# A change to a kernel

A Trainium2 kernel in Tile for eight cores. Each change is traced through the code before it is run; then its result is given, and at the end why.

## The inputs

From the reference program:

~~~python
kernel_name = 'mk_sandwich_d1_jaxref_r8_d74506'
~~~

The reference program's inputs, by name, type and shape, before any split over the cores:

~~~text
L0_attn_x: bfloat16 [16, 256, 128]
L0_attn_w_qkv: bfloat16 [384, 128]
L0_attn_b_qkv: bfloat16 [384]
L0_attn_w_o: bfloat16 [128, 128]
L0_attn_b_o: bfloat16 [128]
L0_ffn_Wqkv: bfloat16 [384, 128]
L0_ffn_bqkv: bfloat16 [384]
L0_ffn_Wo: bfloat16 [128, 128]
L0_ffn_bo: bfloat16 [128]
L0_ffn_g1: bfloat16 [128]
L0_ffn_be1: bfloat16 [128]
L0_ffn_g2: bfloat16 [128]
L0_ffn_be2: bfloat16 [128]
L0_ffn_Wg: bfloat16 [8, 128]
L0_ffn_W1: bfloat16 [8, 128, 512]
L0_ffn_b1: bfloat16 [8, 512]
L0_ffn_W2: bfloat16 [8, 512, 128]
L0_ffn_b2: bfloat16 [8, 128]
~~~

## The kernel

This version passes the check below. Lines that stand in the diff are not repeated here, as marked.

~~~python
from contextlib import ExitStack
import ml_dtypes
import numpy as np
import concourse.bass as bass
import concourse.tile as tile
from concourse import mybir
from concourse.kernels.custom_comms.mesh import tile_mesh_allgather_device, tile_mesh_alltoall_device
F32 = mybir.dt.float32
BF16 = mybir.dt.bfloat16
F16 = mybir.dt.float16
ALU = mybir.AluOpType
AF = mybir.ActivationFunctionType
AX = mybir.AxisListType
EPS = 1e-5
GROUPS = [list(range(8))]
LN_EXP_SET = 6
CAP = 64
def input_shard_spec():
    return {"L0_attn_x": (("core_a", "core_b", "hbm"), None, None)}
def _consts():
    p = np.arange(128)
    eye = np.eye(128)
    pos = p % 8
    bf = np.zeros((128, 7, 128), np.float32)
    bf[:, 0] = eye
    bf[:, 1] = eye - 1.0 / 128
    bf[:, 2] = p[:, None] < p[None, :]
    bf[:, 3] = 1.0
    for r in range(8):
        bf[r, 4] = pos == r
        bf[r, 5] = -30000.0 * (pos != r)
# ... lines 32 to 38 stand in the diff
        f32[:, 128 + k] = (p % 32) // 8 == k
        f32[:, 132 + k] = p + 128 * k
    f32[:, 136:152] = np.tile(float(CAP) * np.arange(8), 2)[None, :]
    f32[:, 152:168] = np.tile(8.0 - np.arange(8), 2)[None, :]
    h = np.zeros((128, 512 + 256), np.float16)
    h[:, :512] = np.arange(512)[None, :]
    h[:, 512:640] = eye
    h[:, 640:768] = 1.0
    return bf.astype(ml_dtypes.bfloat16), f32, h
def kernel(tc: tile.TileContext, ins: dict, outs: list) -> None:
    nc = tc.nc
    out = outs[0]
    x = ins["L0_attn_x"]
    cb_np, cf_np, ch_np = _consts()
    cb_d = nc.inline_tensor(cb_np, name="cb")
    cf_d = nc.inline_tensor(cf_np, name="cf")
    ch_d = nc.inline_tensor(ch_np, name="ch")
    V, A, G, T = nc.vector, nc.scalar, nc.gpsimd, nc.tensor
    with (
        tc.tile_pool(name="const", bufs=1) as cp,
        tc.tile_pool(name="work", bufs=1) as wk,
        tc.tile_pool(name="rot", bufs=3) as rot,
        tc.tile_pool(name="psa", bufs=2, space=bass.MemoryType.PSUM) as psa,
        tc.tile_pool(name="psp", bufs=1, space=bass.MemoryType.PSUM) as psp,
        ExitStack() as st1,
    ):
        A.add_instruction(
            mybir.InstLoadActFuncSet(
                name=nc.get_next_instruction_name(), engine=mybir.EngineType.Activation,
                act_func_set_id=LN_EXP_SET, ins=[], outs=[],
            )
        )
        psb = st1.enter_context(tc.tile_pool(name="psb", bufs=2, space=bass.MemoryType.PSUM))
        def acc(dt=F32, n=512):
            return psa.tile([128, n], dt, name="acc", tag="acc")
        def bank(which, dt=F32, n=512):
            return psp.tile([128, n], dt, name=which, tag=which)
        def wt(shape, dt, name):
            return wk.tile(shape, dt, name=name)
        x0 = wt([128, 4, 128], BF16, "x0")
        for s in range(2):
            (nc.sync, nc.scalar)[s].dma_start(
                out=x0[64 * s : 64 * s + 64, :, :].rearrange("p b d -> p (b d)"),
                in_=x[s].rearrange("(n b) d -> n (b d)", b=4),
            )
        cb = cp.tile([128, cb_np.shape[1]], BF16, name="cb")
# ... lines 85 to 90 stand in the diff
        nc.sync.dma_start(out=brow[0:3, :], in_=ins["L0_attn_b_qkv"][:].rearrange("(t p) -> t p", p=128))
        cf = cp.tile([128, cf_np.shape[1]], F32, name="cf")
        G.dma_start(out=cf[:], in_=cf_d[:, :])
        wo1 = cp.tile([128, 128], BF16, name="wo1")
        nc.sync.dma_start(out=wo1[:], in_=ins["L0_attn_w_o"][:, :])
        nc.sync.dma_start(out=cb[:, 256:], in_=cb_d[:, 256:])
        nc.sync.dma_start(out=brow[3:6, :], in_=ins["L0_ffn_bqkv"][:].rearrange("(t p) -> t p", p=128))
        for k, nm in enumerate(("L0_attn_b_o", "L0_ffn_bo", "L0_ffn_g1", "L0_ffn_be1")):
            nc.sync.dma_start(out=brow[6 + k : 7 + k, :], in_=ins[nm][:].unsqueeze(0))
        wq2 = cp.tile([128, 3, 128], BF16, name="wq2")
        nc.sync.dma_start(out=wq2[:], in_=ins["L0_ffn_Wqkv"][:, :].rearrange("(t p) d -> p t d", p=128))
        wo2 = cp.tile([128, 128], BF16, name="wo2")
        nc.sync.dma_start(out=wo2[:], in_=ins["L0_ffn_Wo"][:, :])
        wg = cp.tile([8, 128], BF16, name="wg")
        nc.sync.dma_start(out=wg[:], in_=ins["L0_ffn_Wg"][:, :])
        gb = cp.tile([128, 4, 128], BF16, name="gb")
        for k, nm in enumerate(("L0_ffn_g1", "L0_ffn_be1", "L0_ffn_g2", "L0_ffn_be2")):
            nc.sync.dma_start(out=gb[:, k, :], in_=ins[nm][:].partition_broadcast(128))
        ch = cp.tile([128, ch_np.shape[1]], F16, name="ch")
        nc.sync.dma_start(out=ch[:], in_=ch_d[:, :])
        iota, ident16, ones16 = ch[:, 0:512], ch[:, 512:640], ch[:, 640:768]
        b1p = cp.tile([128, 4, 128], BF16, name="b1p")
        G.memset(b1p[:], 0.0)
        nc.sync.dma_start(out=b1p[0:8, :, :], in_=ins["L0_ffn_b1"][:, :].rearrange("(k e) (c f) -> (e c) k f", e=2, c=4))
        b2b = cp.tile([128, 4, 128], BF16, name="b2b")
        b2v = ins["L0_ffn_b2"][:, :].rearrange("(k e) d -> e k d", e=2)
        for e in range(2):
            nc.sync.dma_start(out=b2b[64 * e : 64 * e + 64, :, :], in_=b2v[e].partition_broadcast(64))
        w1 = cp.tile([128, 8, 512], BF16, name="w1")
        nc.sync.dma_start(out=w1[:], in_=ins["L0_ffn_W1"][:, :, :].rearrange("e d f -> d e f"))
        w2 = cp.tile([128, 32, 128], BF16, name="w2")
# ... lines 122 to 139 stand in the diff
            )
        a32 = wt([128, 4, 128], F32, "a32")
        a16 = wt([128, 4, 128], BF16, "a16")
        alo = wt([128, 4, 128], BF16, "alo")
        mv, rs = stats(x0, 4, "ln0")
        for b in range(4):
            norm(V, a16[:, b, :], x0[:, b, :], mv, rs, b)
        pt = acc(BF16, 1024)
        for b in range(4):
            T.transpose(pt[:, 128 * b : 128 * b + 128], a16[:, b, :], ident)
        aT = wt([128, 2, 4, 64], BF16, "aT")
        for s in range(2):
            (V.tensor_copy if s == 0 else A.copy)(
                out=aT[:, s], in_=pt[:, 0:512].rearrange("p (b s n) -> p s b n", b=4, s=2)[:, s],
            )
        aT = aT[:].rearrange("p s b t -> p (s b t)")
        def transpose_w(w, name):
            pt = acc(BF16, 1024)
            for t in range(3):
                T.transpose(pt[:, 128 * t : 128 * t + 128], w[:, t, :], ident)
            o = cp.tile([128, 3, 128], BF16, name=name)
            V.tensor_copy(out=o[:].rearrange("p t e -> p (t e)"), in_=pt[:, 0:384])
            return o
        wq1T = transpose_w(wq1, "wq1T")
        pb = acc(BF16, 1024)
        T.transpose(pb[:, 0:3], brow[0:3, :], ident[0:3, 0:3])
        bc1 = cp.tile([128, 3], F32, name="bc1")
        V.tensor_copy(out=bc1[:], in_=pb[:, 0:3])
        kT = wt([128, 512], BF16, "kT")
        qb = wt([128, 512], BF16, "qb")
        q4 = wt([128, 4, 512], BF16, "q4")
        vA = wt([128, 4, 16, 9], BF16, "vA")
        G.memset(vA[:, :, :, 8:9], 1.0)
        for s in range(2):
            cs = slice(256 * s, 256 * s + 256)
            pq = acc()
            T.matmul(pq[:, 0:256], lhsT=wq1T[:, 0, :], rhs=aT[:, cs], start=True, stop=True)
            pk = acc()
            T.matmul(pk[:, 0:256], lhsT=wq1T[:, 1, :], rhs=aT[:, cs], start=True, stop=True)
            V.tensor_scalar(out=qb[:, cs], in0=pq[:, 0:256], scalar1=bc1[:, 0:1], scalar2=None, op0=ALU.add)
            A.activation(out=kT[:, cs], in_=pk[:, 0:256], func=AF.Identity, bias=bc1[:, 1:2])
            for k in range(4):
                V.tensor_scalar(out=q4[:, k, cs], in0=qb[:, cs], scalar1=cf[:, 128 + k : 129 + k], scalar2=None, op0=ALU.mult)
            pv = acc()
            for m in range(2):
# ... lines 185 to 279 stand in the diff
                tc, x1[:].rearrange("p b d -> p (b d)"), x1s[:].rearrange("p b d -> p (b d)"),
# ... lines 281 to 328 stand in the diff
            q2 = wt([128, 4, 256], BF16, "q2%d" % g)
            G.memset(q2[:], 0.0)
            v2 = wt([128, 2, 4, 33], BF16, "v2%d" % g)
# ... lines 332 to 339 stand in the diff
            c32 = wt([128, 2, 128], F32, N("c32"))
            clo = wt([128, 2, 128], BF16, N("clo"))
            for b in range(2):
                norm(V, c16[:, b, :], x1[:, b, :], mv, rs, b)
# ... lines 344 to 446 stand in the diff
            for b in range(2):
# ... lines 448 to 460 stand in the diff
            DT = wt([128, 4, 256], BF16, N("DT"))
# ... lines 462 to 471 stand in the diff
                    for c in range(4):
                        o = 256 * e2 + 64 * c
                        T.matmul(
# ... lines 475 to 505 stand in the diff
            for b in range(2):
                V.tensor_scalar(out=z4[:, b, :], in0=z4[:, b, :], scalar1=mv[:, b, 0:1], scalar2=None, op0=ALU.subtract)
            fin = wt([128, 2, 128], BF16, N("fin"))
            for b in range(2):
                V.scalar_tensor_tensor(out=fin[:, b, :], in0=z4[:, b, :], scalar=rs[:, b : b + 1], in1=x1[:, b, :], op0=ALU.mult, op1=ALU.add)
            return fin
        def gather(g, fin):
            al = wt([128, 8, 256], BF16, "al%d" % g)
            tile_mesh_allgather_device(tc, al[:], fin[:].rearrange("p b d -> p (b d)"), "R p f -> S p R f", replica_groups=GROUPS)
# ... lines 515 to 523 stand in the diff
~~~

## The check

Each version is built for the chip and then run in the instruction-level simulator with its race detector on. The run must end, and the outputs must be finite and agree with the reference within bounds. A version can fail by a data race, a semaphore race, a deadlock, NaN or inf, wrong values, a read of memory that it has not written, or a refusal by the build. The simulator fills memory that was never written with NaN and refuses most reads of bytes that still belong to an earlier tile. Tile gives a tile its slot at its first write; tiles of one tag take their slots in the order in which the code first writes them, while other ready work may be reordered; a deadlock over slots is found when the kernel is built.

## Change 1, to the kernel above

~~~diff
--- before.py
+++ after.py
@@ -32,7 +32,9 @@
     blk = np.zeros((128, 8, 64), np.float32)
     for r in range(8):
         blk[r, r] = 1.0
-    bf = np.concatenate([bf.reshape(128, -1), blk.reshape(128, -1)], 1)
+    base = np.zeros((128, 2, 8), np.float32)
+    base[0] = float(CAP) * np.arange(8)
+    bf = np.concatenate([bf.reshape(128, -1), blk.reshape(128, -1), base.reshape(128, -1)], 1)
     f32 = np.zeros((128, 128 + 4 + 4 + 16 + 16), np.float32)
     f32[:, 0:128] = eye - 1.0 / 128
     for k in range(4):
@@ -85,6 +87,7 @@
         nc.sync.dma_start(out=cb[:, 0:256], in_=cb_d[:, 0:256])
         ident, cen, tri, ones_b, mskl, mskr = (cb[:, 128 * k : 128 * k + 128] for k in range(6))
         blk = cb[:, 896 : 896 + 512]
+        base16 = cb[:, 1408:1424]
         wq1 = cp.tile([128, 3, 128], BF16, name="wq1")
         nc.scalar.dma_start(out=wq1[:], in_=ins["L0_attn_w_qkv"][:, :].rearrange("(t p) d -> p t d", p=128))
         brow = cp.tile([12, 128], BF16, name="brow")
@@ -122,18 +125,23 @@
         nc.sync.dma_start(out=w2[:], in_=ins["L0_ffn_W2"][:, :, :].rearrange("e (c p) d -> p (e c) d", p=128))
         epsc = cp.tile([128, 1], F32, name="epsc")
         V.memset(epsc[:], EPS)
-        def stats(src, n, name):
+        def moments(src, n, name):
             st = wt([128, n, 6], F32, name + "_st")
             mv = wt([128, n, 2], F32, name + "_mv")
-            ln = wt([128, n], F32, name + "_ln")
-            rs = wt([128, n], F32, name + "_rs")
             for b in range(n):
                 V.bn_stats(out=st[:, b, :], in_=src[:, b, :])
             for b in range(n):
                 V.bn_aggr(out=mv[:, b, :], in_=st[:, b, :])
+            return mv
+        def rstd(mv, n, name):
+            ln = wt([128, n], F32, name + "_ln")
+            rs = wt([128, n], F32, name + "_rs")
             A.activation(out=ln[:], in_=mv[:, :, 1], func=AF.Ln, bias=epsc[:])
             A.activation(out=rs[:], in_=ln[:], func=AF.Exp, scale=-0.5)
-            return mv, rs
+            return rs
+        def stats(src, n, name):
+            mv = moments(src, n, name)
+            return mv, rstd(mv, n, name)
         def norm(eng, dst, src, mv, rs, b):
             eng.tensor_scalar(
                 out=dst, in0=src, scalar1=mv[:, b, 0:1], scalar2=rs[:, b : b + 1], op0=ALU.subtract, op1=ALU.mult
@@ -185,95 +193,78 @@
                 t = 2 * s + m
                 T.matmul(pv[:, 128 * m : 128 * m + 128], lhsT=aT[:, 128 * t : 128 * t + 128], rhs=wq1T[:, 2, :], start=True, stop=True)
             V.tensor_copy(out=vA[:, 2 * s : 2 * s + 2, :, 0:8], in_=pv[:, 0:256].rearrange("p (t h c) -> p t h c", t=2, h=16))
-        pb = acc(BF16, 1024)
-        T.transpose(pb[:, 0:12], brow[:], ident[0:12, 0:12])
-        bc = cp.tile([128, 12], F32, name="bc")
-        V.tensor_copy(out=bc[:, 0:10], in_=pb[:, 0:10])
-        bcb = cp.tile([128, 12], BF16, name="bcb")
-        V.tensor_copy(out=bcb[:, 0:10], in_=pb[:, 0:10])
-        pw = acc()
-        T.matmul(pw[:, 0:128], lhsT=wo1[:], rhs=cen, start=True, stop=True)
-        wo1T = cp.tile([128, 128], BF16, name="wo1T")
-        V.tensor_copy(out=wo1T[:], in_=pw[:, 0:128])
-        bo1p = cp.tile([128, 128], BF16, name="bo1p")
-        G.memset(bo1p[:], 0.0)
-        pw = acc()
-        T.matmul(pw[0:1, 0:128], lhsT=bcb[:, 2:3], rhs=wo1T[:], start=True, stop=False)
-        T.matmul(pw[0:1, 0:128], lhsT=bcb[:, 6:7], rhs=cen, start=False, stop=True)
-        V.tensor_copy(out=bo1p[0:1, :], in_=pw[0:1, 0:128])
         for b in range(4):
             norm(G, a32[:, b, :], x0[:, b, :], mv, rs, b)
             G.tensor_tensor(out=alo[:, b, :], in0=a32[:, b, :], in1=a16[:, b, :], op=ALU.subtract)
         SC1 = float(1.0 / np.sqrt(np.float32(128)))
         SC2 = float(1.0 / np.sqrt(32.0))
-        ahead = {}
-        def attention1(g):
-            hT = wt([128, 256], BF16, "hT%d" % g)
-            po = bank("po")
-            pov = po[:, 0:288].rearrange("p (h c) -> p h c", h=32)
-            pr = acc() if g == 0 else bank("pr")
+        sct = {}
+        steps = [(s, ip, m) for s in range(2) for ip in range(2) for m in range(2)]
+        def scores(n):
+            g, (s, ip, m) = n // 8, steps[n % 8]
+            sc = sct[n] = psb.tile([128, 1024], F32, name="sc", tag="big")
+            for i2 in range(2):
+                i = 2 * ip + i2
+                T.matmul(
+                    sc[:, 512 * i2 : 512 * i2 + 512].rearrange("p (j l) -> p j l", j=4),
+                    lhsT=kT[32 * i : 32 * i + 32, 256 * s + 128 * m : 256 * s + 128 * m + 128],
+                    rhs=q4[32 * i : 32 * i + 32, :, 256 * s + 128 * g : 256 * s + 128 * g + 128],
+                    start=True, stop=True, tile_position=(32 * i, 0),
+                )
+        hTs, pos = {}, {}
+        def heads(g, s):
+            po = pos.pop((g, s))
+            pov = po[:, 0:144].rearrange("p (h c) -> p h c", h=16)
+            rc = wt([128, 16], F32, "rc%d%d" % (g, s))
+            V.reciprocal(out=rc[:], in_=pov[:, :, 8])
+            hd = wt([128, 16, 8], BF16, "hd%d%d" % (g, s))
+            V.tensor_tensor(out=hd[:], in0=pov[:, :, 0:8], in1=rc[:].unsqueeze(2).to_broadcast([128, 16, 8]), op=ALU.mult)
+            pt = acc(BF16, 1024)
+            T.transpose(pt[:, 0:128], hd[:].rearrange("p h c -> p (h c)"), ident)
+            V.tensor_copy(
+                out=hTs[g][:].rearrange("p (b s n) -> p s b n", b=2, s=2)[:, s],
+                in_=pt[:, 0:128].rearrange("p (b n) -> p b n", b=2),
+            )
+        def step(n):
+            g, (s, ip, m) = n // 8, steps[n % 8]
+            if n % 8 == 0:
+                hTs[g] = wt([128, 256], BF16, "hT%d" % g)
+            if (ip, m) == (0, 0):
+                pos[g, s] = bank("po%d" % s)
+            e = rot.tile([128, 8, 128], BF16, name="ex", tag="ex")
+            A.activation(out=e[:].rearrange("p j l -> p (j l)"), in_=sct.pop(n)[:], func=AF.Exp, scale=SC1)
+            if n + 2 < 16:
+                scores(n + 2)
+            pov = pos[g, s][:, 0:144].rearrange("p (h c) -> p h c", h=16)
+            for ij in range(8):
+                h = 8 * ip + ij
+                T.matmul(
+                    pov[:, h, :], lhsT=e[:, ij, :], rhs=vA[:, 2 * s + m, h, :],
+                    start=(ip == 0 and m == 0 and ij == 0), stop=(m == 1), skip_group_check=True,
+                )
+        prs, x1ss, lns = {}, {}, {}
+        def residual(g):
+            pr = prs[g] = acc() if g == 0 else bank("po0")
             prv = pr[:, 0:256].rearrange("p (b d) -> p b d", b=2)
-            steps = [(s, ip, m) for s in range(2) for ip in range(2) for m in range(2)]
-            sct = {}
-            def scores(t):
-                s, ip, m = steps[t]
-                sc = sct[t] = psb.tile([128, 1024], F32, name="sc", tag="big")
-                for i2 in range(2):
-                    i = 2 * ip + i2
-                    T.matmul(
-                        sc[:, 512 * i2 : 512 * i2 + 512].rearrange("p (j l) -> p j l", j=4),
-                        lhsT=kT[32 * i : 32 * i + 32, 256 * s + 128 * m : 256 * s + 128 * m + 128],
-                        rhs=q4[32 * i : 32 * i + 32, :, 256 * s + 128 * g : 256 * s + 128 * g + 128],
-                        start=True, stop=True, tile_position=(32 * i, 0),
-                    )
-            if g == 0:
-                scores(0)
-                scores(1)
-            else:
-                sct.update(ahead)
-            for t, (s, ip, m) in enumerate(steps):
-                e = rot.tile([128, 8, 128], BF16, name="ex", tag="ex")
-                A.activation(out=e[:].rearrange("p j l -> p (j l)"), in_=sct[t][:], func=AF.Exp, scale=SC1)
-                if t + 2 < 8:
-                    scores(t + 2)
-                elif g == 0:
-                    g = 1
-                    sct, keep = {}, sct
-                    scores(t - 6)
-                    ahead.update(sct)
-                    g, sct = 0, keep
-                for ij in range(8):
-                    h = 8 * ip + ij
-                    T.matmul(
-                        pov[:, 16 * s + h, :], lhsT=e[:, ij, :], rhs=vA[:, 2 * s + m, h, :],
-                        start=(t == 0 and ij == 0), stop=(m == 1), skip_group_check=True,
-                    )
             for b in range(2):
                 T.matmul(prv[:, b, :], lhsT=ident, rhs=a16[:, 2 * g + b, :], start=(b == 0), stop=False, skip_group_check=True)
                 T.matmul(prv[:, b, :], lhsT=ident, rhs=alo[:, 2 * g + b, :], start=False, stop=False, skip_group_check=True)
                 T.matmul(prv[:, b, :], lhsT=ones_b, rhs=bo1p[:], start=False, stop=False, skip_group_check=True)
-            rc = wt([128, 32], F32, "rc%d" % g)
-            V.reciprocal(out=rc[:], in_=pov[:, :, 8])
-            hd = wt([128, 32, 8], BF16, "hd%d" % g)
-            V.tensor_tensor(out=hd[:], in0=pov[:, :, 0:8], in1=rc[:].unsqueeze(2).to_broadcast([128, 32, 8]), op=ALU.mult)
-            pt = acc(BF16, 1024)
-            for s in range(2):
-                T.transpose(pt[:, 128 * s : 128 * s + 128], hd[:, 16 * s : 16 * s + 16, :].rearrange("p h c -> p (h c)"), ident)
-            V.tensor_copy(
-                out=hT[:].rearrange("p (b s n) -> p s b n", b=2, s=2),
-                in_=pt[:, 0:256].rearrange("p (s b n) -> p s b n", s=2, b=2),
-            )
+        def project(g):
+            prv = prs[g][:, 0:256].rearrange("p (b d) -> p b d", b=2)
             for b in range(2):
                 T.matmul(
-                    prv[:, b, :], lhsT=hT[:, 128 * b : 128 * b + 128], rhs=wo1T[:], start=False, stop=True, skip_group_check=True
+                    prv[:, b, :], lhsT=hTs[g][:, 128 * b : 128 * b + 128], rhs=wo1T[:], start=False, stop=True, skip_group_check=True
                 )
-            mv, rs = stats(prv, 2, "ln1%d" % g)
-            x1s = wt([128, 2, 128], F32, "x1s%d" % g)
+            lns[g] = moments(prv, 2, "ln1%d" % g)
+        def finish1(g):
+            prv = prs[g][:, 0:256].rearrange("p (b d) -> p b d", b=2)
+            rs = rstd(lns[g], 2, "ln1%d" % g)
+            x1s = x1ss[g] = wt([128, 2, 128], F32, "x1s%d" % g)
             for b in range(2):
                 V.scalar_tensor_tensor(
                     out=x1s[:, b, :], in0=prv[:, b, :], scalar=rs[:, b : b + 1], in1=x0[:, 2 * g + b, :], op0=ALU.mult, op1=ALU.add
                 )
-            return x1s
         def exchange(g, x1s):
             x1 = wt([128, 2, 128], F32, "x1%d" % g)
             tile_mesh_alltoall_device(
@@ -281,48 +272,66 @@
                 pattern="R (s S a) f -> S (R s a) f", sizes={"S": 8, "R": 8, "s": 2, "a": 8}, replica_groups=GROUPS,
             )
             return x1
-        x1s0 = attention1(0)
-        x1_0 = exchange(0, x1s0)
-        wq2T = transpose_w(wq2, "wq2T")
-        pb = acc(BF16, 1024)
-        T.transpose(pb[:, 0:128], wo2[:], ident)
-        T.transpose(pb[:, 128:136], wg[:], ident[0:8, 0:8])
-        wo2T = cp.tile([128, 128], BF16, name="wo2T")
-        V.tensor_copy(out=wo2T[:], in_=pb[:, 0:128])
-        wgT = cp.tile([128, 8], BF16, name="wgT")
-        V.tensor_copy(out=wgT[:], in_=pb[:, 128:136])
-        bo2p = cp.tile([128, 128], BF16, name="bo2p")
+        def cpt(shape, dt, name):
+            return cp.tile(shape, dt, name=name)
+        bc, bcb = cpt([128, 12], F32, "bc"), cpt([128, 12], BF16, "bcb")
+        wo1T, wq2T, wo2T = cpt([128, 128], BF16, "wo1T"), cpt([128, 3, 128], BF16, "wq2T"), cpt([128, 128], BF16, "wo2T")
+        wgT, wgp, bo2c = cpt([128, 8], BF16, "wgT"), cpt([128, 8], F32, "wgp"), cpt([128, 1], F32, "bo2c")
+        bo1p, bo2p = cpt([128, 128], BF16, "bo1p"), cpt([128, 128], BF16, "bo2p")
+        gch, gcl, goh, gol = (cpt([128, 8], BF16, n) for n in ("gch", "gcl", "goh", "gol"))
+        colb, lc = cpt([128, 2, 128], BF16, "colb"), cpt([128, 8], F32, "lc")
+        G.memset(bo1p[:], 0.0)
         G.memset(bo2p[:], 0.0)
-        pw = acc()
-        T.matmul(pw[0:1, 0:128], lhsT=bcb[:, 5:6], rhs=wo2T[:], start=True, stop=False)
-        T.matmul(pw[0:1, 0:128], lhsT=bcb[:, 7:8], rhs=ident, start=False, stop=True)
-        V.tensor_copy(out=bo2p[0:1, :], in_=pw[0:1, 0:128])
-        wgp = cp.tile([128, 8], F32, name="wgp")
-        V.tensor_scalar(out=wgp[:], in0=wgT[:], scalar1=bc[:, 8:9], scalar2=None, op0=ALU.mult)
-        pw = acc()
-        T.matmul(pw[:, 0:8], lhsT=cf[:, 0:128], rhs=wgp[:], start=True, stop=True)
-        def split(src, name):
-            hi = cp.tile([128, 8], BF16, name=name + "h")
-            lo = cp.tile([128, 8], BF16, name=name + "l")
-            V.tensor_copy(out=hi[:], in_=src)
-            V.tensor_tensor(out=lo[:], in0=src, in1=hi[:], op=ALU.subtract)
-            return hi, lo
-        gch, gcl = split(pw[:, 0:8], "gc")
-        pw = acc()
-        T.matmul(pw[:, 0:8], lhsT=wo2[:], rhs=gch[:], start=True, stop=False)
-        T.matmul(pw[:, 0:8], lhsT=wo2[:], rhs=gcl[:], start=False, stop=True)
-        goh, gol = split(pw[:, 0:8], "go")
-        colb = cp.tile([128, 2, 128], BF16, name="colb")
-        pw = acc()
-        T.matmul(pw[:, 0:1], lhsT=wo2T[:], rhs=bcb[:, 5:6], start=True, stop=True)
-        bo2c = cp.tile([128, 1], F32, name="bo2c")
-        V.tensor_tensor(out=bo2c[:], in0=pw[:, 0:1], in1=bc[:, 7:8], op=ALU.add)
-        V.tensor_copy(out=colb[:, 0, :], in_=bo2c[:].to_broadcast([128, 128]))
-        V.tensor_copy(out=colb[:, 1, :], in_=bc[:, 9:10].to_broadcast([128, 128]))
-        pw = acc()
-        T.matmul(pw[:, 0:8], lhsT=colb[:, 1, :], rhs=wgT[:], start=True, stop=True)
-        lc = cp.tile([128, 2, 8], F32, name="lc")
-        V.tensor_copy(out=lc[:], in_=pw[:, 0:8].unsqueeze(1).to_broadcast([128, 2, 8]))
+        def prep():
+            pb = acc(BF16, 1024)
+            T.transpose(pb[:, 0:12], brow[:], ident[0:12, 0:12])
+            pw = acc()
+            T.matmul(pw[:, 0:128], lhsT=wo1[:], rhs=cen, start=True, stop=True)
+            V.tensor_copy(out=bc[:, 0:10], in_=pb[:, 0:10])
+            V.tensor_copy(out=bcb[:, 0:10], in_=pb[:, 0:10])
+            V.tensor_copy(out=wo1T[:], in_=pw[:, 0:128])
+            yield
+            pw = acc()
+            T.matmul(pw[0:1, 0:128], lhsT=bcb[:, 2:3], rhs=wo1T[:], start=True, stop=False)
+            T.matmul(pw[0:1, 0:128], lhsT=bcb[:, 6:7], rhs=cen, start=False, stop=True)
+            V.tensor_copy(out=bo1p[0:1, :], in_=pw[0:1, 0:128])
+            yield
+            pt = acc(BF16, 1024)
+            for t in range(3):
+                T.transpose(pt[:, 128 * t : 128 * t + 128], wq2[:, t, :], ident)
+            V.tensor_copy(out=wq2T[:].rearrange("p t e -> p (t e)"), in_=pt[:, 0:384])
+            yield
+            pb = acc(BF16, 1024)
+            T.transpose(pb[:, 0:128], wo2[:], ident)
+            T.transpose(pb[:, 128:136], wg[:], ident[0:8, 0:8])
+            V.tensor_copy(out=wo2T[:], in_=pb[:, 0:128])
+            V.tensor_copy(out=wgT[:], in_=pb[:, 128:136])
+            V.tensor_scalar(out=wgp[:], in0=wgT[:], scalar1=bc[:, 8:9], scalar2=None, op0=ALU.mult)
+            V.tensor_copy(out=colb[:, 1, :], in_=bc[:, 9:10].to_broadcast([128, 128]))
+            yield
+            pw = acc()
+            T.matmul(pw[:, 0:8], lhsT=cf[:, 0:128], rhs=wgp[:], start=True, stop=True)
+            V.tensor_copy(out=gch[:], in_=pw[:, 0:8])
+            V.tensor_tensor(out=gcl[:], in0=pw[:, 0:8], in1=gch[:], op=ALU.subtract)
+            yield
+            pw = acc()
+            T.matmul(pw[0:1, 0:128], lhsT=bcb[:, 5:6], rhs=wo2T[:], start=True, stop=False)
+            T.matmul(pw[0:1, 0:128], lhsT=bcb[:, 7:8], rhs=ident, start=False, stop=True)
+            V.tensor_copy(out=bo2p[0:1, :], in_=pw[0:1, 0:128])
+            pw = acc()
+            T.matmul(pw[:, 0:1], lhsT=wo2T[:], rhs=bcb[:, 5:6], start=True, stop=True)
+            V.tensor_tensor(out=bo2c[:], in0=pw[:, 0:1], in1=bc[:, 7:8], op=ALU.add)
+            V.tensor_copy(out=colb[:, 0, :], in_=bo2c[:].to_broadcast([128, 128]))
+            yield
+            pw = acc()
+            T.matmul(pw[:, 0:8], lhsT=wo2[:], rhs=gch[:], start=True, stop=False)
+            T.matmul(pw[:, 0:8], lhsT=wo2[:], rhs=gcl[:], start=False, stop=True)
+            V.tensor_copy(out=goh[:], in_=pw[:, 0:8])
+            V.tensor_tensor(out=gol[:], in0=pw[:, 0:8], in1=goh[:], op=ALU.subtract)
+            pw = acc()
+            T.matmul(pw[:, 0:8], lhsT=colb[:, 1, :], rhs=wgT[:], start=True, stop=True)
+            V.tensor_copy(out=lc[:], in_=pw[:, 0:8])
+            yield
         g1b, be1b, g2b, be2b = (gb[:, k, :] for k in range(4))
         q2s, v2s = [], []
         for g in range(2):
@@ -332,8 +341,42 @@
             G.memset(v2[:, :, :, 32:33], 1.0)
             q2s.append(q2)
             v2s.append(v2)
+        x1 = [None, None]
+        pieces = prep()
+        ET = mybir.EngineType
+        with tc.manual_schedule(engines={ET.PE, ET.Activation, ET.DVE}):
+            scores(0)
+            scores(1)
+            for n in range(16):
+                step(n)
+                if n == 4:
+                    heads(0, 0)
+                elif n == 6:
+                    residual(0)
+                elif n == 8:
+                    heads(0, 1)
+                    project(0)
+                elif n == 11:
+                    finish1(0)
+                    x1[0] = exchange(0, x1ss[0])
+                elif n == 13:
+                    heads(1, 0)
+                elif n == 14:
+                    residual(1)
+                if n not in (4, 6, 8, 9):
+                    next(pieces, None)
+            heads(1, 1)
+            project(1)
+            finish1(1)
+            x1[1] = exchange(1, x1ss[1])
+        st1.close()
+        psc = st1.enter_context(tc.tile_pool(name="psc", bufs=4, space=bass.MemoryType.PSUM))
         def layer2(g, x1):
             N = lambda nm: "%s%d" % (nm, g)
+            def bk(tag, dt=F32, n=512):
+                if g == 1:
+                    return psc.tile([128, n], dt, name="cc", tag="cc")
+                return acc(dt, n) if tag == "acc" else bank(tag, dt, n)
             ev = V.tensor_copy if g == 0 else A.copy
             mv, rs = stats(x1, 2, N("ln2"))
             c16 = wt([128, 2, 128], BF16, N("c16"))
@@ -344,103 +387,112 @@
             for b in range(2):
                 norm(G, c32[:, b, :], x1[:, b, :], mv, rs, b)
                 G.tensor_tensor(out=clo[:, b, :], in0=c32[:, b, :], in1=c16[:, b, :], op=ALU.subtract)
-            pt = acc(BF16, 1024)
+            pt = bk("acc", BF16, 1024)
             for b in range(2):
                 T.transpose(pt[:, 128 * b : 128 * b + 128], c16[:, b, :], ident)
             cT = wt([128, 256], BF16, N("cT"))
             ev(out=cT[:], in_=pt[:, 0:256])
-            pq = acc()
+            pq = bk("acc")
             T.matmul(pq[:, 0:256], lhsT=wq2T[:, 0, :], rhs=cT[:], start=True, stop=True)
-            pk = acc()
+            pk = bk("acc")
             T.matmul(pk[:, 0:256], lhsT=wq2T[:, 1, :], rhs=cT[:], start=True, stop=True)
             q2, v2 = q2s[g], v2s[g]
+            k2 = wt([128, 256], BF16, N("k2"))
+            if g == 1:
+                A.activation(out=k2[:], in_=pk[:, 0:256], func=AF.Identity, bias=bc[:, 4:5])
+            else:
+                V.tensor_scalar(out=k2[:], in0=pk[:, 0:256], scalar1=bc[:, 4:5], scalar2=None, op0=ALU.add)
             for h in range(4):
                 ps = slice(32 * h, 32 * h + 32)
-                if g == 1 and h % 2:
+                if h == 3:
                     A.activation(out=q2[ps, h, :], in_=pq[ps, 0:256], func=AF.Identity, bias=bc[ps, 3:4])
                 else:
                     V.tensor_scalar(out=q2[ps, h, :], in0=pq[ps, 0:256], scalar1=bc[ps, 3:4], scalar2=None, op0=ALU.add)
-            k2 = wt([128, 256], BF16, N("k2"))
-            A.activation(out=k2[:], in_=pk[:, 0:256], func=AF.Identity, bias=bc[:, 4:5])
-            pv = acc()
+            pv = bk("acc")
             for b in range(2):
                 T.matmul(pv[:, 128 * b : 128 * b + 128], lhsT=cT[:, 128 * b : 128 * b + 128], rhs=wq2T[:, 2, :], start=True, stop=True)
-            V.tensor_copy(out=v2[:, :, :, 0:32], in_=pv[:, 0:256].rearrange("p (t h c) -> p t h c", t=2, h=4))
-            po = acc()
+            ev(out=v2[:, :, :, 0:32], in_=pv[:, 0:256].rearrange("p (t h c) -> p t h c", t=2, h=4))
+            po = bk("po1")
             pov = po[:, 0:264].rearrange("p (b h c) -> p b h c", b=2, h=4)
             h2 = wt([128, 2, 128], BF16, N("h2"))
-            for b in range(2):
-                sc = acc()
+            scs = []
+            for b in range(2):
+                sc = bk("acc")
+                scs.append(sc)
                 scv = sc[:].rearrange("p (h q) -> p h q", h=4)
                 T.matmul(scv, lhsT=mskl, rhs=mskr.unsqueeze(1).to_broadcast([128, 4, 128]), start=True, stop=False)
                 T.matmul(scv, lhsT=k2[:, 128 * b : 128 * b + 128], rhs=q2[:, :, 128 * b : 128 * b + 128], start=False, stop=True)
+            for b in range(2):
                 e = rot.tile([128, 4, 128], BF16, name="e2", tag="e2")
-                A.activation(out=e[:].rearrange("p h q -> p (h q)"), in_=sc[:], func=AF.Exp, scale=SC2)
+                A.activation(out=e[:].rearrange("p h q -> p (h q)"), in_=scs[b][:], func=AF.Exp, scale=SC2)
                 for h in range(4):
-                    T.matmul(pov[:, b, h, :], lhsT=e[:, h, :], rhs=v2[:, b, h, :], start=True, stop=True)
-                rc = rot.tile([128, 4], F32, name="rc2", tag="rc2")
-                V.reciprocal(out=rc[:], in_=pov[:, b, :, 32])
-                V.tensor_tensor(
-                    out=h2[:, b, :].rearrange("p (h c) -> p h c", h=4), in0=pov[:, b, :, 0:32],
-                    in1=rc[:].unsqueeze(2).to_broadcast([128, 4, 32]), op=ALU.mult,
-                )
-            pt = acc(BF16, 1024)
+                    T.matmul(
+                        pov[:, b, h, :], lhsT=e[:, h, :], rhs=v2[:, b, h, :],
+                        start=(b == 0 and h == 0), stop=True, skip_group_check=True,
+                    )
+            rc = wt([128, 2, 4], F32, N("rc2"))
+            V.reciprocal(out=rc[:], in_=pov[:, :, :, 32])
+            V.tensor_tensor(
+                out=h2[:].rearrange("p b (h c) -> p b h c", h=4), in0=pov[:, :, :, 0:32],
+                in1=rc[:].unsqueeze(3).to_broadcast([128, 2, 4, 32]), op=ALU.mult,
+            )
+            pt = bk("acc", BF16, 1024)
             for b in range(2):
                 T.transpose(pt[:, 128 * b : 128 * b + 128], clo[:, b, :], ident)
             cTl = wt([128, 256], BF16, N("cTl"))
             ev(out=cTl[:], in_=pt[:, 0:256])
-            pr = acc()
+            pr = bk("po0")
             prv = pr[:, 0:256].rearrange("p (b d) -> p b d", b=2)
-            pg = acc()
-            pgv = pg[:, 0:16].rearrange("p (b e) -> p b e", b=2)
+            for b in range(2):
+                T.matmul(prv[:, b, :], lhsT=ident, rhs=c16[:, b, :], start=(b == 0), stop=False, skip_group_check=True)
+                T.matmul(prv[:, b, :], lhsT=ident, rhs=clo[:, b, :], start=False, stop=False, skip_group_check=True)
+                T.matmul(prv[:, b, :], lhsT=ones_b, rhs=bo2p[:], start=False, stop=False, skip_group_check=True)
             h2T = wt([128, 2, 128], BF16, N("h2T"))
-            pt = acc(BF16, 1024)
+            pt = bk("acc", BF16, 1024)
             for b in range(2):
                 T.transpose(pt[:, 128 * b : 128 * b + 128], h2[:, b, :], ident)
             ev(out=h2T[:].rearrange("p b d -> p (b d)"), in_=pt[:, 0:256])
             for b in range(2):
+                T.matmul(prv[:, b, :], lhsT=h2T[:, b, :], rhs=wo2T[:], start=False, stop=True, skip_group_check=True)
+            pg = bk("po1")
+            pgv = pg[:, 0:16].rearrange("p (b e) -> p b e", b=2)
+            for b in range(2):
                 bs = slice(128 * b, 128 * b + 128)
-                T.matmul(pgv[:, b, :], lhsT=cT[:, bs], rhs=gch[:], start=True, stop=False)
-                T.matmul(pgv[:, b, :], lhsT=cT[:, bs], rhs=gcl[:], start=False, stop=False)
-                T.matmul(pgv[:, b, :], lhsT=cTl[:, bs], rhs=gch[:], start=False, stop=False)
-                T.matmul(pgv[:, b, :], lhsT=colb[:, 0, :], rhs=gch[:], start=False, stop=False)
-                T.matmul(pgv[:, b, :], lhsT=h2T[:, b, :], rhs=goh[:], start=False, stop=False)
-                T.matmul(pgv[:, b, :], lhsT=h2T[:, b, :], rhs=gol[:], start=False, stop=True)
-            for b in range(2):
-                T.matmul(prv[:, b, :], lhsT=ident, rhs=c16[:, b, :], start=True, stop=False)
-                T.matmul(prv[:, b, :], lhsT=ident, rhs=clo[:, b, :], start=False, stop=False)
-                T.matmul(prv[:, b, :], lhsT=ones_b, rhs=bo2p[:], start=False, stop=False)
-                T.matmul(prv[:, b, :], lhsT=h2T[:, b, :], rhs=wo2T[:], start=False, stop=True)
+                kw = dict(skip_group_check=True)
+                T.matmul(pgv[:, b, :], lhsT=cT[:, bs], rhs=gch[:], start=(b == 0), stop=False, **kw)
+                T.matmul(pgv[:, b, :], lhsT=cT[:, bs], rhs=gcl[:], start=False, stop=False, **kw)
+                T.matmul(pgv[:, b, :], lhsT=cTl[:, bs], rhs=gch[:], start=False, stop=False, **kw)
+                T.matmul(pgv[:, b, :], lhsT=colb[:, 0, :], rhs=gch[:], start=False, stop=False, **kw)
+                T.matmul(pgv[:, b, :], lhsT=h2T[:, b, :], rhs=goh[:], start=False, stop=False, **kw)
+                T.matmul(pgv[:, b, :], lhsT=h2T[:, b, :], rhs=gol[:], start=False, stop=True, **kw)
             mv, rs = stats(prv, 2, N("ln3"))
             u = wt([128, 2, 128], F32, N("u"))
             y16 = wt([128, 2, 128], BF16, N("y16"))
-            y32 = wt([128, 2, 128], F32, N("y32"))
             for b in range(2):
                 V.scalar_tensor_tensor(out=u[:, b, :], in0=prv[:, b, :], scalar=mv[:, b, 0:1], in1=g1b, op0=ALU.subtract, op1=ALU.mult)
             lg = wt([128, 2, 8], F32, N("lg"))
             mx = wt([128, 2], F32, N("mx"))
+            mi = wt([128, 2], F32, N("mi"))
             oh = wt([128, 2, 8], BF16, N("oh"))
             sl = wt([128, 2, 8], F32, N("sl"))
             slot = wt([128, 2], F32, N("slot"))
             rank8 = cf[:, 152:168].rearrange("p (b e) -> p b e", b=2)
             bc8 = lambda t: t[:].unsqueeze(2).to_broadcast([128, 2, 8])
-            V.tensor_tensor(out=lg[:], in0=pgv, in1=bc8(rs), op=ALU.mult)
-            V.tensor_tensor(out=lg[:], in0=lg[:], in1=lc[:], op=ALU.add)
+            for b in range(2):
+                V.scalar_tensor_tensor(out=lg[:, b, :], in0=pgv[:, b, :], scalar=rs[:, b : b + 1], in1=lc[:], op0=ALU.mult, op1=ALU.add)
             V.tensor_reduce(out=mx[:], in_=lg[:], axis=AX.X, op=ALU.max)
-            V.tensor_tensor(out=lg[:], in0=lg[:], in1=bc8(mx), op=ALU.is_ge)
-            V.tensor_tensor(out=lg[:], in0=lg[:], in1=rank8, op=ALU.mult)
-            V.tensor_reduce(out=mx[:], in_=lg[:], axis=AX.X, op=ALU.max)
-            V.tensor_tensor(out=oh[:], in0=rank8, in1=bc8(mx), op=ALU.is_equal)
+            for b in range(2):
+                V.scalar_tensor_tensor(out=lg[:, b, :], in0=lg[:, b, :], scalar=mx[:, b : b + 1], in1=rank8[:, b, :], op0=ALU.is_ge, op1=ALU.mult)
+            V.tensor_reduce(out=mi[:], in_=lg[:], axis=AX.X, op=ALU.max)
+            V.tensor_tensor(out=oh[:], in0=rank8, in1=bc8(mi), op=ALU.is_equal)
             for b in range(2):
                 V.scalar_tensor_tensor(out=y16[:, b, :], in0=u[:, b, :], scalar=rs[:, b : b + 1], in1=be1b, op0=ALU.mult, op1=ALU.add)
-                G.tensor_scalar(out=y32[:, b, :], in0=u[:, b, :], scalar1=rs[:, b : b + 1], scalar2=None, op0=ALU.mult)
-                G.tensor_tensor(out=y32[:, b, :], in0=y32[:, b, :], in1=be1b, op=ALU.add)
-            pp = acc()
+            pp = bk("po1")
             ppv = pp[:, 0:16].rearrange("p (b e) -> p b e", b=2)
-            T.matmul(pp[:, 0:16], lhsT=tri, rhs=oh[:].rearrange("p b e -> p (b e)"), start=True, stop=False, skip_group_check=True)
+            T.matmul(pp[:, 0:16], lhsT=ones_b, rhs=base16, start=True, stop=False, skip_group_check=True)
+            T.matmul(pp[:, 0:16], lhsT=tri, rhs=oh[:].rearrange("p b e -> p (b e)"), start=False, stop=False, skip_group_check=True)
             T.matmul(ppv[:, 1, :], lhsT=ones_b, rhs=oh[:, 0, :], start=False, stop=True, skip_group_check=True)
-            V.tensor_tensor(out=sl[:], in0=ppv, in1=cf[:, 136:152].rearrange("p (b e) -> p b e", b=2), op=ALU.add)
-            V.tensor_tensor(out=sl[:], in0=sl[:], in1=oh[:], op=ALU.mult)
+            V.tensor_tensor(out=sl[:], in0=ppv, in1=oh[:], op=ALU.mult)
             V.tensor_reduce(out=slot[:], in_=sl[:], axis=AX.X, op=ALU.add)
             D = wt([128, 2, 512], BF16, N("D"))
             dg = wt([128, 2, 128], F16, N("dg"))
@@ -448,13 +500,13 @@
                 V.tensor_scalar(out=D[:, b, :], in0=iota, scalar1=slot[:, b : b + 1], scalar2=None, op0=ALU.is_equal)
             for b in range(2):
                 V.tensor_scalar(out=dg[:, b, :], in0=ident16, scalar1=slot[:, b : b + 1], scalar2=None, op0=ALU.mult)
-            pd = acc()
+            pd = bk("acc")
             for b in range(2):
                 T.matmul(pd[:], lhsT=y16[:, b, :], rhs=D[:, b, :], start=(b == 0), stop=(b == 1))
             xd = wt([128, 512], BF16, N("xd"))
             A.copy(out=xd[:, 0:256], in_=pd[:, 0:256])
             V.tensor_copy(out=xd[:, 256:512], in_=pd[:, 256:512])
-            ps = acc()
+            ps = bk("po1")
             T.matmul(ps[:, 0:256], lhsT=ones16, rhs=dg[:].rearrange("p b t -> p (b t)"), start=True, stop=True)
             slb = wt([128, 256], F16, N("slb"))
             A.copy(out=slb[:], in_=ps[:, 0:256])
@@ -462,10 +514,13 @@
             for k in range(4):
                 V.tensor_scalar(out=DT[:, k, :], in0=slb[:], scalar1=cf[:, 132 + k : 133 + k], scalar2=None, op0=ALU.is_equal)
             osb = wt([128, 4, 128], BF16, N("osb"))
-            pm = psa.tile([128, 512], F32, name="pm", tag="acc")
+            pm = bk("po0")
             pmv = pm[:, 0:256].rearrange("p (b d) -> p b d", b=2)
-            for k in range(4):
-                ph = acc()
+            for b in range(2):
+                T.matmul(pmv[:, b, :], lhsT=ident, rhs=y16[:, b, :], start=(b == 0), stop=False, skip_group_check=True)
+            hes = {}
+            def up(k):
+                ph = bk("acc")
                 T.matmul(ph[:], lhsT=b1p[:, k, :], rhs=blk, start=True, stop=False, skip_group_check=True)
                 for e2 in range(2):
                     e = 2 * k + e2
@@ -475,31 +530,41 @@
                             ph[:, o : o + 64], lhsT=w1[:, e, 128 * c : 128 * c + 128], rhs=xd[:, 64 * e : 64 * e + 64],
                             start=False, stop=(e2 == 1 and c == 3), skip_group_check=True,
                         )
-                he = rot.tile([128, 2, 4, 64], BF16, name="he", tag="he")
+                he = hes[k] = rot.tile([128, 2, 4, 64], BF16, name="he", tag="he")
                 hev = he[:].rearrange("p e c t -> p (e c t)")
-                if k % 2:
+                if k % 2 == 0:
                     A.activation(out=hev, in_=ph[:], func=AF.Relu)
                 else:
                     V.tensor_scalar(out=hev, in0=ph[:], scalar1=0.0, scalar2=None, op0=ALU.max)
-                po = acc()
+            def down(k):
+                po = bk("po1")
                 for c in range(4):
                     for e2 in range(2):
                         T.matmul(
-                            po[64 * e2 : 64 * e2 + 64, 0:128], lhsT=he[:, e2, c, :], rhs=w2[:, 4 * (2 * k + e2) + c, :],
+                            po[64 * e2 : 64 * e2 + 64, 0:128], lhsT=hes[k][:, e2, c, :], rhs=w2[:, 4 * (2 * k + e2) + c, :],
                             start=(c == 0), stop=(c == 3), tile_position=(0, 64 * e2),
                         )
                 V.tensor_tensor(out=osb[:, k, :], in0=po[:, 0:128], in1=b2b[:, k, :], op=ALU.add)
+            def combine(k):
                 for b in range(2):
                     T.matmul(
                         pmv[:, b, :], lhsT=DT[:, k, 128 * b : 128 * b + 128], rhs=osb[:, k, :],
-                        start=(k == 0 and b == 0), stop=(k == 3), skip_group_check=True,
+                        start=False, stop=(k == 3), skip_group_check=True,
                     )
+            up(0)
+            up(1)
+            for k in range(4):
+                down(k)
+                if k + 2 < 4:
+                    up(k + 2)
+                if k:
+                    combine(k - 1)
+            combine(3)
             z = wt([128, 2, 128], F32, N("z"))
-            V.tensor_tensor(out=z[:], in0=pmv, in1=y32[:], op=ALU.add)
-            mv, rs = stats(z, 2, N("ln4"))
+            mv, rs = stats(pmv, 2, N("ln4"))
             z4 = wt([128, 2, 128], F32, N("z4"))
             for b in range(2):
-                V.scalar_tensor_tensor(out=z[:, b, :], in0=z[:, b, :], scalar=mv[:, b, 0:1], in1=g2b, op0=ALU.subtract, op1=ALU.mult)
+                V.scalar_tensor_tensor(out=z[:, b, :], in0=pmv[:, b, :], scalar=mv[:, b, 0:1], in1=g2b, op0=ALU.subtract, op1=ALU.mult)
             for b in range(2):
                 V.scalar_tensor_tensor(out=z4[:, b, :], in0=z[:, b, :], scalar=rs[:, b : b + 1], in1=be2b, op0=ALU.mult, op1=ALU.add)
             mv, rs = stats(z4, 2, N("ln5"))
@@ -515,9 +580,5 @@
             ov = out[:, :, :].rearrange("s (R a g b) d -> g R s a (b d)", R=8, a=8, g=2)[g]
             for R in range(8):
                 (nc.sync if R % 2 else nc.scalar).dma_start(out=ov[R], in_=al[:, R, :])
-        x1s1 = attention1(1)
-        x1_1 = exchange(1, x1s1)
-        f0 = layer2(0, x1_0)
-        gather(0, f0)
-        f1 = layer2(1, x1_1)
-        gather(1, f1)
+        for g in range(2):
+            gather(g, layer2(g, x1[g]))
~~~

### Trace

1. Hunks in order:
- `_consts`: `cb` grows by 16 columns; `base16` names them.
- `stats` splits into `moments` and `rstd`.
- Attention 1 becomes `scores`/`heads`/`step`/`residual`/`project`/`finish1`. PSUM tags `po`, `pr` become `po0`, `po1`; `big` and `acc` stay.
- The weight preparation becomes the generator `prep`, writing `cp` tiles made beforehand.
- A `tc.manual_schedule` block orders PE, Activation and DVE; `psb` is then closed and `psc` opened with four slots.
- `layer2` takes its banks through `bk`; several groups start only once per bank; the slot base enters by matmul; `y32` goes; the expert loop is pipelined.
- The tail calls `gather(g, layer2(g, x1[g]))`.

2. Constants. 7*128 = 896, plus 512 = 1408, plus 16 = 1424, so `cb[:, 1408:1424]` is exactly the new part. Its bytes arrive by `cb[:, 256:]`. Only row 0 of `base` is nonzero, so `lhsT=ones_b, rhs=base16` gives every partition 64*e once per expert. The largest value, 448, is exact in bf16. The old add of `cf[:, 136:152]` had the same layout.

3. PSUM space. `psa` has 2 banks, `po0` and `po1` one each, and `big` two slots of 4 KiB, which is 4 banks: 8 in all. After `st1.close()`, `psc` takes 4 banks in place of those 4. `st1` is the last context of the `with`, so pools still close in nested order.

4. `big` rotation. `scores(0)` and `scores(1)` fill both slots. In `step(0)`, `sct.pop(0)` feeds the Exp, and `scores(2)` follows that read in code. At n = 6, `scores(8)` begins g = 1; at n = 13, `scores(15)` is last, and n = 14 makes none. Every popped key has been made.

5. `po0` and `po1` by hand. Steps 0 to 3 write (0,0) in `po0`; step 4 opens (0,1) in `po1`; `heads(0, 0)` follows step 4. Step 8 reopens `po0` as (1,0), after that read. `heads(0, 1)` follows step 8, and step 12 reopens `po1`. `heads(1, 0)` at 13 frees `po0` before `residual(1)` at 14 writes it. No tile waits on a reader placed later.

6. Accumulation bits. In a `po` bank only the first matmul has `start`. The Trainium skill's PSUM page says such a matmul clears the whole bank's bits over the quadrants written, and later matmuls without it overwrite where the bit is clear. Head 0 covers all 128 partitions, so heads 1 to 15 overwrite at m = 0 and add at m = 1. The `ip = 1` heads have columns 72 to 143, still clear. `residual` starts at b = 0 only; b = 1 overwrites, and `project` adds.

7. Can the two `acc` slots deadlock under a fixed engine order? Pieces run at n = 0, 1, 2, 3, 5, 7 and 10. Before n = 6 the largest demand is piece 1, with `pb` and `pw` together, both read at its end. `residual(0)` holds one slot from n = 6 to `finish1(0)` at n = 11. Inside that span piece 6 uses `pw`, copies it to `bo2p`, then writes the second `pw`; `heads(0, 1)` uses one `pt`; piece 7 uses two in succession. Each needs only the other slot, released by an earlier DVE read. Allocation from a free pool suffices, and the old expert loop's held `pm` beside changing `ph` and `po` needed the same. No cycle.

8. First reads of prepared tiles. `bo1p` gets its Pool memset before the block and row 0 in piece 2 at n = 1, and is read at n = 6. `wo1T` is written at n = 0 and read at n = 8. `gch` is written in piece 5, read in piece 7; `colb[:, 1, :]` in piece 4, read in piece 7; `bo2c` and `colb[:, 0, :]` in piece 6. Piece 7 writes `goh`, `gol` and `lc`, so all seven pieces have run before `layer2`. The transpose takes 12 rows of `brow` of which the printed loads fill 0 to 9, but a transpose moves row r to column r, and only columns 0:10 are copied out.

9. Head transposes. `pt[:, 0:128]` is ordered (b n) for one `s`, and the copy writes `[:, s]` of (b s n). Both halves exist before `project(0)` at n = 8 and `project(1)` after the loop.

10. `layer2(0)` slots. `pq` and `pk` hold both `acc` slots; `pv` needs one, freed by `k2` or by the four `q2` reads, which need only those tiles. The two `scs` follow, freed by their Exps. `po1` serves `po`, `pg`, `pp`, `ps` and then each `down`; the last reads are `h2`, `lg`, `sl`, `slb` and `osb`, each before the next write. `po0` passes from `pr`, last read by `u` and `stats`, to `pm`, whose operand `y16` depends on `u`.

11. `layer2(1)` with four `cc` slots. At `down(0)`, `pm`, `ph1` and the `down(0)` output take at most three of the four. `up(2)` needs one more, and `ph0` is released by `he0`, which `down(0)` needed already. `he` has three slots: k = 3 takes the slot of k = 0 after `down(0)`. No cycle.

12. Groups in `layer2`. `pov` starts at (0,0) alone; the other seven ranges overwrite. `pgv` and `pmv` start at b = 0 and their b = 1 ranges find clear bits. `combine` with `start=False` adds on the y16 seed, which came through the PE and so set the bits. `pp` starts over all 16 columns.

13. Operand legality. Each new DVE form takes one tensor from PSUM: `lg` has `pgv` with `lc` in SBUF, `z` has `pmv` with `g2b`, `gcl` has `pw` with `gch`. The wide `h2` multiply has three free dims at most. Pool touches no PSUM in the changed lines.

14. Routing arithmetic. `lg` is now pgv*rs + lc, the same formula. `(lg >= mx) * rank8`, the maximum into `mi`, and `is_equal` repeat the old choice; `lc` is [128, 8], matching each slice.

15. Does dropping `y32` break accuracy? The residual is now bf16 y, a relative rounding of about 2^-9, while routing uses its own path with split weights. It then passes normalisations and is added to `x1` in a bf16 result. The error is of the order of the output's own rounding; the bounds are not printed.

16. The interior of `tile_mesh_alltoall_device` under the manual order is not printed. `x1s` is written before each call, and `x1[0]` is used only in `layer2`.

17. Weighing. No certain fault appears. The riskiest new access is the `acc` slot held by `prs[0]` across pieces 6 and 7 and `heads(0, 1)` under fixed order; it closes because each intervening tile has its DVE read before the next `acc()`. The remaining doubts are the unseen exchange and the bf16 residual. The forecast is a pass.

Verdict before the run: it passes the check (chance of passing: 82 in 100).

### Result

The version passed the check.

## Why change 1 passed

A near version deadlocked:

~~~text
concourse.bass_interp.DeadlockException: Deadlock detected!
Tile po0_428 (needed by I-434, InstMatmult from kernel.py::241) is waiting for a slot of tag 'po0' (without tag= or offset=, a tile's tag is its name) of pool 'psp' (bufs=1); all of that tag's slots are held by po0_399.
If the tiles on a line above must be live at the same time, raise bufs= for their tag or give some of them another tag.
Core 0, ins I-435, InstMatmult from kernel.py::241 deadlocked waiting for instruction I-434, InstMatmult from kernel.py::241 to start in instruction I-435
[cut]
~~~

From that version to this one:

~~~diff
--- before.py
+++ after.py
@@ -245,5 +245,5 @@
         prs, x1ss, lns = {}, {}, {}
         def residual(g):
-            pr = prs[g] = bank("po0")
+            pr = prs[g] = acc() if g == 0 else bank("po0")
             prv = pr[:, 0:256].rearrange("p (b d) -> p b d", b=2)
             for b in range(2):
~~~

The place most easily broken is the single slot of `po0`, because PE follows the written order inside `tc.manual_schedule`. By the code, `po0` holds `(0,0)` until `heads(0, 0)` reads it after step 4, and step 8 opens it again as `(1,0)` through `bank("po%d" % s)`.

Between them, `residual(0)` runs after step 6. Its `prs[0]` is written again by `project(0)` after step 8 and read by `finish1(0)` after step 11. `pr = prs[g] = acc() if g == 0 else bank("po0")` puts it in `psa`, so `po0` is free at step 8. `residual(1)` may use `po0`: it follows `heads(1, 0)`, and no step opens that tag again.

The near version had `pr = prs[g] = bank("po0")` for both groups. `po0_428` then waits for a slot "held by po0_399"; line 241, four lines above `prs, x1ss, lns = {}, {}, {}` at 245, is the `T.matmul(` of `step`, so these are the `(1,0)` tile of step 8 and, before it in the tag's order, `prs[0]`. The PE matmul of step 8 waits for a release that needs `project(0)`, later on the same PE order, and `finish1(0)`.

The deciding rule, from the message and the code: with `bufs=1`, a tile's last accessor must not stand behind the next same-tag tile's first write in a fixed order.

On a chip. No chip run of this version is shown, and a pass in the simulator leaves that open.

The trace in hindsight. The forecast was right. Steps 5 and 7 decided it: step 5 follows `po0` through steps 0, 4, 8 and 14, and step 7 puts `prs[0]` in `acc` from n = 6 to n = 11 with one slot left for pieces 6 and 7 and `heads(0, 1)`.

Step 8 is false where it lists first reads: "`wo1T` is written at n = 0 and read at n = 8". Piece 2 already reads it at n = 1 through `rhs=wo1T[:]`; the write in piece 1 still comes first. The same list gives piece 7 for `gch`, but piece 5 already reads it through `in1=gch[:]`, right after writing it.

Step 16 rested on an exchange that is not printed, and step 15 on bounds that are not printed; the pass settles both for the check.

To carry over. When a change fixes an engine's order and interleaves two groups over a one-slot PSUM tag, list each tile of that tag from first write to last accessor, and check that no later tile of the tag is first written inside that span.
